# A change to a kernel

A Trainium2 kernel in Tile. Each change is traced through the code before it is run; then its result is given, and at the end why.

## The inputs

From the reference program:

~~~python
kernel_name = 'mk_adaln_d1_jaxref_r8_563a82'
_drawn_inputs = setup_inputs
def setup_inputs(seed: int=0):
    np.random.seed(seed)
    _w = jnp.asarray
    def _L0_attn_setup():
        import jax, jax.numpy as jnp
        import numpy as np
        D_HEAD = 64
        MASK_FILL = -1000000.0
        key = jax.random.key(seed)
        ks = jax.random.split(key, 5)
        batch, seq, d_model, n_heads, d_head = (4, 256, 128, 16, D_HEAD)
        bound_qkv = float(np.sqrt(6.0 / (d_model + n_heads * d_head)))
        bound_out = float(np.sqrt(6.0 / (d_head + n_heads * d_model)))
        return {'resid': jax.random.normal(ks[0], (batch, seq, d_model), dtype=jnp.float32), 'W_Q': jax.random.uniform(ks[1], (d_model, n_heads, d_head), jnp.float32, -bound_qkv, bound_qkv), 'W_K': jax.random.uniform(ks[2], (d_model, n_heads, d_head), jnp.float32, -bound_qkv, bound_qkv), 'W_V': jax.random.uniform(ks[3], (d_model, n_heads, d_head), jnp.float32, -bound_qkv, bound_qkv), 'W_out': jax.random.uniform(ks[4], (d_head, n_heads, d_model), jnp.float32, -bound_out, bound_out), 'b_out': jnp.zeros((d_model,), dtype=jnp.float32)}
    _L0_attn_in = _L0_attn_setup()
    def _L0_ffn_setup():
        import jax, jax.numpy as jnp
        import numpy as np
        from jax import lax
        D = 128
        H = 512
        E = 8
        TOPK = 2
        key = jax.random.key(seed)
        ks = jax.random.split(key, 7)
        s = 0.02
        return {'x': jax.random.normal(ks[0], (2, 256, D), dtype=jnp.float32), 'W1': jax.random.normal(ks[1], (E, D, H), dtype=jnp.float32) * s, 'b1': jnp.zeros((E, H), dtype=jnp.float32), 'W2': jax.random.normal(ks[2], (E, H, D), dtype=jnp.float32) * s, 'b2': jnp.zeros((E, D), dtype=jnp.float32), 'Wr': jax.random.normal(ks[3], (D, E), dtype=jnp.float32) * s, 'br': jnp.zeros((E,), dtype=jnp.float32)}
    _L0_ffn_in = _L0_ffn_setup()
    _L0_c = _w((lambda *s: np.random.randn(*s).astype(np.float32) * 0.05)(16, 128))
    _L0_wmod = _w((lambda *s: np.random.randn(*s).astype(np.float32) * 0.05)(128, 6 * 128) * 128 ** (-0.5))
    _d = {'L0_attn_resid': _L0_attn_in['resid'], 'L0_attn_W_Q': _L0_attn_in['W_Q'], 'L0_attn_W_K': _L0_attn_in['W_K'], 'L0_attn_W_V': _L0_attn_in['W_V'], 'L0_attn_W_out': _L0_attn_in['W_out'], 'L0_attn_b_out': _L0_attn_in['b_out'], 'L0_ffn_W1': _L0_ffn_in['W1'], 'L0_ffn_b1': _L0_ffn_in['b1'], 'L0_ffn_W2': _L0_ffn_in['W2'], 'L0_ffn_b2': _L0_ffn_in['b2'], 'L0_ffn_Wr': _L0_ffn_in['Wr'], 'L0_ffn_br': _L0_ffn_in['br'], 'L0_c': _L0_c, 'L0_wmod': _L0_wmod}
    _x0 = _d['L0_attn_resid']
    _d['L0_attn_resid'] = jax.random.normal(jax.random.fold_in(jax.random.key(seed), 1), (16, 512, 128), dtype=_x0.dtype)
    del _x0
    return _d
def setup_inputs(seed=0):
    import zlib
    import numpy as np
    out = dict(_drawn_inputs(seed))
    spreads = {'L0_attn_b_out': (0.0, 0.338),
     'L0_ffn_b1': (0.0, 0.8),
     'L0_ffn_b2': (0.0, 0.487),
     'L0_ffn_br': (0.0, 0.46)}
    factors = {'L0_attn_W_Q': 8.0,
     'L0_attn_W_K': 8.0,
     'L0_attn_W_V': 4.134,
     'L0_attn_W_out': 4.081,
     'L0_ffn_W1': 5.97,
     'L0_ffn_W2': 5.39,
     'L0_ffn_Wr': 3.655}
    for name, (base, spread) in spreads.items():
        noise = np.random.default_rng([zlib.crc32(name.encode()), seed]).standard_normal(out[name].shape)
        drawn = base * np.exp(spread * noise) if base else spread * noise
        out[name] = jnp.asarray(drawn.astype(out[name].dtype))
    for name, factor in factors.items():
        out[name] = (out[name] * factor).astype(out[name].dtype)
    return out
~~~

## The kernel

This version passes the check below. Parts that the changes do not touch are left out, as marked.

~~~python
from contextlib import ExitStack
import concourse.bass as bass
import concourse.tile as tile
from concourse import mybir
from concourse._compat import with_exitstack
from concourse.bass import ts
from concourse.masks import make_causal_mask, make_identity
FP = mybir.dt.float32
I32 = mybir.dt.int32
AF = mybir.ActivationFunctionType
ALU = mybir.AluOpType
AX = mybir.AxisListType
P = 128
# ... lines 14 to 16 left out
def kernel_body(
    ctx: ExitStack,
    tc: tile.TileContext,
    resid: bass.AP,
    w_q: bass.AP,
    w_k: bass.AP,
    w_v: bass.AP,
    w_out: bass.AP,
    b_out: bass.AP,
    w1: bass.AP,
    b1: bass.AP,
    w2: bass.AP,
    b2: bass.AP,
    w_r: bass.AP,
    b_r: bass.AP,
    c: bass.AP,
    wmod: bass.AP,
    out: bass.AP,
):
    nc = tc.nc
    B, S, D = resid.shape
    NH, DH = w_q.shape[1:]
    E, _, HID = w1.shape
    assert D == P and 2 * DH == P and S == 512 and NH == 16 and E == 8
    NT = S // P
    NP = NH // 2
    VH = 2 if NH * DH > 512 else 1
# ... lines 44 to 50 stand in the diff
    NO_ROW = 1 << 24
    def tiles_after(g, elements):
        return 2 * elements * S // TT[g] + E - 1
    NST = [tiles_after(g, len(members)) for g, members in enumerate(GROUPS)]
    FRESH = [S // n for n in TT]
    ROWW = HID + NHC * D + D + NHC
    QSCALE = 1.0 / float(DH) ** 0.5
    const = ctx.enter_context(tc.tile_pool(name="const", bufs=1))
    work = ctx.enter_context(tc.tile_pool(name="work", bufs=2))
    small = ctx.enter_context(tc.tile_pool(name="small", bufs=3))
    ring = ctx.enter_context(tc.tile_pool(name="ring", bufs=4, space=bass.MemoryType.PSUM))
    def banks(name):
        return ring.tile([P, 2, 512], FP, tag="ring", name=name)
    def bank(name):
        return banks(name)[:, 0, :]
    rt = ctx.enter_context(tc.tile_pool(name="rt", bufs=1))
    dram = ctx.enter_context(tc.tile_pool(name="dram", bufs=1, space=bass.MemoryType.DRAM))
    ET = mybir.EngineType
    in_order = tc.manual_schedule(engines={ET.PE, ET.DVE, ET.Activation, ET.SP})
    in_order.__enter__()
    class Pinned:
        last, free = None, []
        def behind(self, ins, others):
            for other in others:
                tc.add_manual_dep(
                    ins,
# ... lines 77 to 94 left out
    x_tiles = {}
# ... lines 96 to 98 left out
        x_tiles[b] = x
    load_x(0)
    wmod_sb = work.tile([P, 6, D], FP, tag="pT", name="wmod_sb")
# ... lines 102 to 109 left out
    wo_sb = const.tile([P, NP, D], FP, name="wo_sb")
# ... lines 111 to 113 left out
    bo_sb = const.tile([P, D], FP, name="bo_sb")
# ... lines 115 to 121 left out
    ident = const.tile([P, P], FP, name="ident")
# ... lines 123 to 129 left out
    nc.scalar.activation(sg, c_sb, AF.Exp, scale=-1.0)
# ... lines 131 to 133 left out
    ps = bank("ps_scT")
# ... lines 135 to 137 left out
    ps = bank("ps_mod")
    for k, j in enumerate((0, 1)):
        nc.tensor.matmul(ps[:, k * B : (k + 1) * B], wmod_sb[:, j, :], scT, start=True, stop=True)
    modT = const.tile([P, 2, B], FP, name="modT")
    nc.vector.tensor_copy(modT.rearrange("p k b -> p (k b)"), ps[:, : 2 * B])
    nc.vector.tensor_scalar_add(modT[:, 1, :], modT[:, 1, :], 1.0)
    ps = bank("ps_gate")
# ... lines 145 to 158 left out
    ps = bank("ps_ss")
# ... lines 160 to 164 left out
    def gate_rows(b, k, name):
        ps = bank(f"ps_{name}_{b}")
        nc.tensor.matmul(ps[:, :D], ident[:, b : b + 1].to_broadcast([P, P]), gate_full[:, k * D : (k + 1) * D], start=True, stop=True)
        g = small.tile([P, D], FP, tag="gate", name=f"{name}_{b}", bufs=2)
        def copy():
            nc.scalar.copy(g, ps[:, :D])
            return g
        return copy
    gates = {}
    def gate_a(b):
        copy = gate_rows(b, 0, "ga")
        evictions.append(lambda: gates.update({b: copy()}))
    ps = bank("ps_b1")
# ... lines 178 to 180 left out
    wall = dram.tile([E * P, ROWW], FP, name="wall")
# ... lines 182 to 209 left out
    after = const.tile([P, P], FP, name="after")
# ... lines 211 to 231 left out
    evictions = []
    def layernorm(b, which, half_of):
        x = x_tiles[b]
        n = f"{b}_{which}"
        if half_of == 0:
            mv = small.tile([P, NT, nc.vector.BN_AGGR_DIM], FP, tag="mv", name=f"mv_{n}", bufs=2)
            rstd = small.tile([P, NT], FP, tag="rstd", name=f"rstd_{n}", bufs=2)
            xn = work.tile([P, NT, D], FP, tag="xn", name=f"xn_{n}")
            xn_tiles[b, which] = (xn, mv, rstd)
        xn, mv, rstd = xn_tiles[b, which]
        st = small.tile([P, 2, nc.vector.BN_STATS_DIM], FP, tag="st", name=f"st_{n}_{half_of}", bufs=2)
# ... lines 243 to 247 left out
            nc.vector.tensor_scalar_add(rstd, mv[:, :, 1], EPS)
    def deviation(b, which):
        _, _, rstd = xn_tiles[b, which]
        gpsimd.tensor_tensor(rstd, rstd, half, ALU.pow)
    def normalise(b, which, half_of):
        xn, mv, rstd = xn_tiles[b, which]
        for t in range(2 * half_of, 2 * half_of + 2):
            nc.vector.tensor_scalar(
                xn[:, t, :], x_tiles[b][:, t, :], mv[:, t, 0:1], rstd[:, t : t + 1], ALU.subtract, ALU.mult
            )
    def transposed(b, hT):
        xn, _, _ = xn_tiles.pop((b, 0))
# ... lines 260 to 267 stand in the diff
        ps = bank(f"ps_row_{b}")
        nc.tensor.matmul(ps[:, : 2 * D], ident[:, b : b + 1].to_broadcast([P, P]), shift_scale, start=True, stop=True)
        row = small.tile([P, 2 * D], FP, tag="row", name=f"row_{b}", bufs=2)
        row_tiles[b] = row
        evictions.append(lambda: nc.scalar.copy(row, ps[:, : 2 * D]))
    h2 = {}
    h2_rows = {b: dram.tile([S, D], FP, name=f"h2_rows_{b}") for b in range(B)}
    x_rows = {b: dram.tile([S, D], FP, name=f"x_rows_{b}") for b in range(B)}
    def in_rows(a):
        return a.rearrange("(t p) d -> p t d", p=P)
    def kept(a):
        return a.rearrange("(p t) d -> p t d", p=P)
    offs = {}
    def offset(b):
        _, mv, rstd = xn_tiles[b, 1]
        offs[b] = small.tile([P, NT], FP, tag="off", name=f"off_{b}", bufs=2)
        nc.vector.scalar_tensor_tensor(offs[b], mv[:, :, 0], -1.0, rstd, ALU.mult, ALU.mult)
    def second_norm(b):
        x = x_tiles[b]
        xn, _, rstd = xn_tiles.pop((b, 1))
        row = row_tiles.pop(b)
        off = offs.pop(b)
        for t in range(NT):
            gpsimd.tensor_scalar(
                xn[:, t, :], x[:, t, :], rstd[:, t : t + 1], off[:, t : t + 1], ALU.mult, ALU.add
            )
        full = [P, NT, D]
# ... lines 295 to 302 stand in the diff
    zT_tiles = {}
    pT_tiles = {}
    p_tiles = {}
    def project_qk(b, n):
        ps = banks(f"ps_qk_{b}_{n}")
        nc.tensor.matmul(ps[:, 0, :], wq_sb[:, ts(n, P)], hT1[b], start=True, stop=True)
        nc.tensor.matmul(ps[:, 1, :], wk_sb[:, ts(n, P)], hT1[b], start=True, stop=True)
        qk = work.tile([P, 2, S], FP, tag="qk", name=f"qk_{b}_{n}")
        qk_tiles[b, n] = qk
        evictions.append(lambda: nc.scalar.copy(qk, ps))
    def project_v(b, vh, half_of):
        if half_of == 0:
            v_tiles[b, vh] = work.tile([P, NT, VW], FP, tag="v", name=f"v_{b}_{vh}")
        v = v_tiles[b, vh]
        ps = banks(f"ps_v_{b}_{vh}_{half_of}")
        for k in range(2):
            t = 2 * half_of + k
            nc.tensor.matmul(ps[:, k, :], hT1[b][:, ts(t, P)], wv_sb[:, ts(vh, VW)], start=True, stop=True)
        evictions.append(lambda: nc.scalar.copy(v[:, 2 * half_of : 2 * half_of + 2, :], ps))
    def evict():
        while evictions:
            evictions.pop(0)()
    def scores(b, n, tiles):
        qk = qk_tiles[b, n]
        ps = banks(f"sc_{b}_{n}_{tiles[0]}")
        width = sum((i + 1) * P for i in tiles)
        p = work.tile([P, 2, width], FP, tag=f"p_{tiles[0]}", name=f"p_{b}_{n}_{tiles[0]}")
        off = 0
# ... lines 331 to 340 left out
    def masked_max(b, n, i):
        ps, p, r = p_tiles[b, n, i]
# ... lines 343 to 346 left out
        for j in range(2):
            nc.vector.tensor_tensor_reduce(
# ... lines 349 to 351 left out
                scale=-QSCALE,
# ... lines 353 to 357 left out
    def exps(b, n, i):
        _, p, r = p_tiles[b, n, i]
        nmax, den, _ = stats[b, n, i]
# ... lines 361 to 364 left out
    def divide(b, n, i):
        _, p, r = p_tiles[b, n, i]
        _, den, rden = stats.pop((b, n, i))
        nc.vector.reciprocal(rden, den)
        for j in range(2):
            gpsimd.tensor_scalar(p[:, j, r], p[:, j, r], rden[:, j : j + 1], 1.0, ALU.mult, ALU.mult)
    def transposes(b, n, tiles):
        if tiles[0] == NT - 1:
            pT_tiles[b, n] = work.tile([P, 2, NT, S], FP, tag="pT", name=f"pT_{b}_{n}")
        pT = pT_tiles[b, n]
        ps = banks(f"ps_pT_{b}_{n}_{tiles[0]}")
        copies = []
        off = 0
        for i in tiles:
            _, p, r = p_tiles.pop((b, n, i))
            at = r.start
            for j in range(2):
                for t in range(i + 1):
                    nc.tensor.transpose(
                        ps[:, j, off + t * P : off + (t + 1) * P], p[:, j, at + t * P : at + (t + 1) * P], ident
                    )
            copies.append((i, off))
            off += (i + 1) * P
        def copy():
            for i, off in copies:
                nc.vector.tensor_copy(
                    pT[:, :, : i + 1, ts(i, P)],
# ... lines 392 to 401 stand in the diff
                    ps[j * DH : (j + 1) * DH, t * P : S],
                    v[:, t, col + j * DH : col + (j + 1) * DH],
                    pT[:, j, t, t * P : S],
                    start=(t == 0),
                    stop=(t == NT - 1),
                )
        zT = work.tile([P, S], FP, tag="zT", name=f"zT_{b}_{n}", bufs=NP + 2)
        zT_tiles[b, n] = zT
        return lambda: nc.scalar.copy(zT, ps)
    def attend(cur, prev, nxt, beside=None):
        beside = beside or {}
        def do(what):
            for task in beside.get(what, ()):
                task()
        if cur:
            scores(*cur, (3,))
            scores(*cur, (2,))
            scores(*cur, (1, 0))
            for i in (3, 2):
                masked_max(*cur, i)
                exps(*cur, i)
        if prev:
# ... lines 424 to 429 stand in the diff
                masked_max(*cur, i)
                exps(*cur, i)
            divide(*cur, 2)
        if prev:
            z_copy()
        do("a")
        if cur:
            divide(*cur, 1)
        do("b")
        if cur:
            divide(*cur, 0)
            copy = transposes(*cur, (3,))
        do("units")
        if cur:
            copy()
# ... lines 445 to 453 stand in the diff
    def project_out(b, half_of):
        ps = bank(f"ps_o_{b}_{half_of}")
        attn_out[b, half_of] = ps
        for t in range(2 * half_of, 2 * half_of + 2):
            for n in range(NP):
                nc.tensor.matmul(
                    ps[:, ts(t % 2, D)],
                    zT_tiles[b, n][:, ts(t, P)],
                    wo_sb[:, n, :],
                    start=(n == 0),
                    stop=(n == NP - 1),
                )
    def projected(b, half_of):
        if half_of == 0:
            attn_sum[b] = work.tile([P, NT, D], FP, tag="o", name=f"o_{b}", bufs=1)
        ps = attn_out.pop((b, half_of))
        nc.vector.tensor_tensor(
# ... lines 471 to 476 stand in the diff
    def attended(b, half_of):
        x = x_tiles[b][:, 2 * half_of : 2 * half_of + 2, :]
        o = attn_sum[b][:, 2 * half_of : 2 * half_of + 2, :]
        gpsimd.tensor_tensor(o, o, gates[b].unsqueeze(1).to_broadcast([P, 2, D]), ALU.mult)
        gpsimd.tensor_tensor(x, x, o, ALU.add)
    logit_banks = {}
    def logits(b):
        ps = bank(f"ps_r_{b}")
        for t in range(NT):
            nc.tensor.matmul(ps[:, ts(t, E)], hT2[b][:, ts(t, P)], wr_sb, start=True, stop=True)
        logit_banks[b] = ps
    more = const.tile([P, B * NT, E], FP, name="more")
    weight = const.tile([P, 2, B * NT], FP, name="weight")
    chosen_by = {}
    def weights(b):
        ps = logit_banks.pop(b)
        lg = small.tile([P, NT, E], FP, tag="lg", name=f"lg_{b}", bufs=2)
        top = small.tile([P, NT, 8], FP, tag="top", name=f"top_{b}", bufs=2)
        wt, sel = (small.tile([P, NT, E], FP, tag=what, name=f"{what}_{b}", bufs=2) for what in ("wt", "sel"))
        chosen_by[b] = wt, sel
        full = [P, NT, E]
        ps3 = ps[:, : NT * E].rearrange("p (t e) -> p t e", e=E)
        nc.vector.tensor_tensor(lg, ps3, br_sb.unsqueeze(1).to_broadcast(full), ALU.add)
        for t in range(NT):
            nc.vector.max(top[:, t, :], lg[:, t, :])
        nc.vector.tensor_tensor(wt, lg, top[:, :, 0:1].to_broadcast(full), ALU.subtract)
        nc.vector.tensor_tensor(sel, lg, top[:, :, 1:2].to_broadcast(full), ALU.is_ge)
        nc.scalar.activation(wt, wt, AF.Exp)
    def share(b):
        wt, sel = chosen_by[b]
# ... lines 507 to 516 left out
        ps = bank(f"ps_hT2_{b}")
# ... lines 518 to 520 left out
    def in_parts(b, **parts):
        return {name: (lambda f=f, a=a: f(b, *a)) for name, (f, *a) in parts.items()}
    def starting(b):
        return in_parts(
            b,
            ln0=(layernorm, 0, 0),
            ln1=(layernorm, 0, 1),
            dev=(deviation, 0),
            norm0=(normalise, 0, 0),
            norm1=(normalise, 0, 1),
            hT=(first_hT,),
            v0=(project_v, 0, 0),
            v1=(project_v, 0, 1),
        )
    def finishing(b):
        return in_parts(
            b,
            ga=(gate_a,),
            o0=(project_out, 0),
            o1=(project_out, 1),
            add0=(projected, 0),
            add1=(projected, 1),
            x0=(attended, 0),
            x1=(attended, 1),
            row=(modulation_rows,),
            ln0=(layernorm, 1, 0),
            ln1=(layernorm, 1, 1),
# ... lines 548 to 553 stand in the diff
            share=(share,),
        )
    class Group:
        def __init__(self, g):
            def state(name, shape):
                t = rt.tile(shape, FP, tag=f"{name}_{g}", name=f"{name}_{g}")
                nc.gpsimd.memset(t, 0.0)
                return t
            self.room = state("room", [P, E])
            self.at = state("at", [P, E])
            self.ends = state("ends", [P, 1 + len(GROUPS[g]) * E])
            self.step = state("step", [P, len(GROUPS[g]), E])
            nc.gpsimd.memset(self.step[:, :, : E - 1], 1.0)
            nc.gpsimd.memset(self.step[:, :, E - 1 :], 1.0 - E)
    groups = [Group(g) for g in range(len(GROUPS))]
# ... lines 569 to 572 left out
    rows_of = {}
    def route(b):
        g = GROUP_OF[b]
        G = groups[g]
        i = b - GROUPS[g][0]
        at = slice(b * NT, (b + 1) * NT)
        full, both = [P, NT, E], [P, 2, NT, E]
        tiles = {}
        def tmp(name, shape, dtype=FP, bufs=1):
            tiles[name] = rt.tile(shape, dtype, tag=name, name=f"{name}_{b}", bufs=bufs)
            return tiles[name]
        def choose():
            wt, sel = chosen_by[b]
# ... lines 586 to 602 left out
        def count():
            ps = tiles["ps"] = bank(f"ps_count_{b}")[:, : E * (NT + 1)]
# ... lines 605 to 608 left out
        def rank():
            pos = tmp("upto", [P, E, NT + 1])
            nc.vector.tensor_copy(pos.rearrange("p e t -> p (e t)"), tiles["ps"])
            tiles["pos"] = pos[:, :, :NT].rearrange("p e t -> p t e")
            tiles["now"] = pos[:, :, NT]
        def extend():
# ... lines 615 to 640 left out
        def place():
# ... lines 642 to 645 left out
            nc.vector.tensor_tensor(pos, pos, tiles["to_new"].unsqueeze(1).to_broadcast(full), ALU.add)
            nc.vector.tensor_tensor(pos, pos, room, ALU.add)
        def pick():
            wt, _ = chosen_by.pop(b)
            chosen = tiles["chosen"]
            part = tmp("part", both)
            pos = tiles["pos"]
            nc.vector.tensor_tensor(part, chosen, pos.unsqueeze(1).to_broadcast(both), ALU.mult)
            where = tmp("where", [P, 2, NT])
            nc.vector.tensor_reduce(where, part, AX.X, ALU.add)
            slots_of[b] = tmp("slot", [P, 2, NT], I32, bufs=2)
            nc.vector.tensor_copy(slots_of[b], where)
            nc.vector.tensor_tensor(part, chosen, wt.unsqueeze(1).to_broadcast(both), ALU.mult)
            nc.vector.tensor_reduce(weight[:, :, at], part, AX.X, ALU.add)
        def carry_on():
            new = tiles["new"]
            kept_on = tmp("kept_on", [P, E])
            nc.vector.scalar_tensor_tensor(kept_on, new, 0.0, tiles["back"], ALU.is_equal, ALU.mult)
            nc.vector.tensor_tensor(G.at, tiles["to_new"], tiles["now"], ALU.add)
            nc.vector.tensor_tensor(G.at, G.at, kept_on, ALU.add)
            nc.vector.scalar_tensor_tensor(G.room, new, float(TT[g]), tiles["lack"], ALU.mult, ALU.subtract)
        def experts():
            past = tmp(f"past_{g}", [P, len(GROUPS[g]), E])
            flat = "p i e -> p (i e)"
            nc.vector.scalar_tensor_tensor(
                past.rearrange(flat), G.ends[:, 1:], tile_of, G.step.rearrange(flat), ALU.is_le, ALU.mult
# ... lines 672 to 681 stand in the diff
        if b == GROUPS[g][-1]:
            parts["experts"] = experts
        return parts
    def scattering(b):
        g = GROUP_OF[b]
        rows = [work.tile([P, NT, D + 1], FP, tag="rows", name=f"rows_{b}_{r}") for r in range(2)]
        for r in range(2):
            nc.sync.dma_start(out=rows[r][:, :, :D], in_=kept(h2_rows[b]))
        yield
        for r in range(2):
            gpsimd.iota(
                rows[r].bitcast(I32)[:, :, D],
                pattern=[[1, NT]],
                base=((b - GROUPS[g][0]) * 2 + r) * S,
                channel_multiplier=NT,
            )
            for t in range(NT):
                ins = gpsimd.call(
                    "indirect_dma_start",
                    True,
                    out=hs[g],
                    out_offset=bass.IndirectOffsetOnAxis(ap=slots_of[b][:, r, t : t + 1], axis=0),
                    in_=rows[r][:, t, :],
                    in_offset=None,
                )
                tc.declare_no_dep(ins.ins, group=f"scatter_{g}", reason="rows of their own")
                tc.add_to_no_dep_group(f"scatter_{g}", ins.ins)
                scattered.setdefault(g, []).append(ins.ins)
                yield
    def behind_all(ins, others, reason):
        for other in others:
            tc.add_manual_dep(
                ins,
                other.name,
                mybir.DependencyInfo(mybir.DependencyClass.Sync, mybir.DependencyReason.DATA),
                reason=reason,
# ... lines 718 to 738 stand in the diff
        for j in range(2):
            if k + j < len(TILES):
                g, s = TILES[k + j]
                load = nc.sync.dma_start(
                    out=row_blocks[k][:, j, : C[g]],
                    in_=hs[g][s * TT[g] : (s + 1) * TT[g], :].rearrange("(p c) d -> p c d", c=C[g]),
                )
                if s == 0:
                    behind_all(load.ins, scattered[g], "rows of slots")
    to_rows = {}
    def slot_rows(k):
        g, _ = TILES[k]
        h = row_blocks[k // 2 * 2][:, k % 2]
        ps = bank(f"ps_hs_{k}")
        for c in range(C[g]):
            nc.tensor.transpose(ps[:, ts(c, P)], h[:, c, :D], ident)
        hT = work.tile([P, TT[g]], FP, tag="hT1", name=f"hsT_{k}")
        nc.vector.tensor_copy(hT, ps[:, : TT[g]])
        to_rows[k] = small.tile([P, C[g]], I32, tag="to_rows", name=f"to_rows_{k}", bufs=16)
        nc.vector.tensor_copy(to_rows[k], h.bitcast(I32)[:, : C[g], D])
        return hT
    def slot_hidden(k, hT):
        n = TT[TILES[k][0]]
        wts = slot_weights(k)
        hid = work.tile([P, NHC, n], FP, tag="p_3", name=f"hid_{k}")
        ps = banks(f"ps_h_{k}")
# ... lines 765 to 777 left out
        ps = bank(f"ps_e_{k}")
# ... lines 779 to 795 left out
    sent = {}
    fetched_by = []
    def slot_send(k):
        g, _ = TILES[k]
        sent[k] = []
        for c in range(C[g]):
            ins = gpsimd.call(
# ... lines 803 to 805 left out
                out_offset=bass.IndirectOffsetOnAxis(ap=to_rows[k][:, c : c + 1], axis=0),
                in_=y_blocks[k // YB][:, k % YB, c, :],
                in_offset=None,
                bounds_check=2 * len(GROUPS[g]) * S - 1,
                oob_is_err=False,
            )
            sent[k].append(ins.ins)
            tc.declare_no_dep(ins.ins, group=f"result_{g}", reason="rows of their own")
            tc.add_to_no_dep_group(f"result_{g}", ins.ins)
            for fetch_ins in fetched_by:
                tc.declare_no_dep(ins.ins, fetch_ins, reason="rows of elements that are complete")
    def slots():
        n = len(TILES)
        hT = {0: slot_rows(0)}
        hid = {}
        for k in range(n + 1):
            if k % 2 == 0 and k + 6 < n:
                slot_load(k + 6)
            if k < n:
                hid[k] = slot_hidden(k, hT.pop(k))
            if k + 1 < n:
                hT[k + 1] = slot_rows(k + 1)
            if k > 1:
# ... lines 829 to 844 stand in the diff
            ins = gpsimd.dma_start(out=got, in_=rows).ins
            for k, sends in sent.items():
                if k < tiles_after(0, i + 1):
                    behind_all(ins, sends, "rows of this element")
                else:
                    for send in sends:
# ... lines 851 to 874 stand in the diff
        m = min(3, E - e)
        if m <= 0:
            return
        wts = work.tile([P, 3, ROWW], FP, tag="pT", name=f"dense_w_{e}_{len(blocks)}")
        for j in range(m):
            nc.sync.dma_start(out=wts[:, j, :], in_=wall[(e + j) * P : (e + j + 1) * P, :])
        dense_blocks.append(wts)
    def dense_hidden(e, wts, hT):
        halves = []
        for k in range(0, NHC, 2):
            hid = work.tile([P, 2, S], FP, tag=("qk", "p_3")[k // 2], name=f"dense_hid_{e}_{k}")
            halves.append(hid)
            ps = banks(f"ps_dh_{e}_{k}")
            for j in range(2):
                nc.tensor.matmul(ps[:, j, :], wts[:, ts(k + j, P)], hT, start=True, stop=True)
            for j in range(2):
                at = ROWW - NHC + k + j
                nc.scalar.activation(hid[:, j, :], ps[:, j, :], AF.Gelu, bias=wts[:, at : at + 1])
        return halves
    def dense_out(e, wts, hid, wt, y):
        ps = bank(f"ps_de_{e}")
        for t in range(NT):
            for k in range(NHC):
                nc.tensor.matmul(
                    ps[:, ts(t, D)],
                    hid[k // 2][:, k % 2, ts(t, P)],
# ... lines 901 to 904 left out
        o = work.tile([P, NT, D], FP, tag="xn", name=f"dense_o_{e}")
# ... lines 906 to 916 left out
    def dense(b, hT, x, wt):
        gb = gate_rows(b, 1, "gb")()
# ... lines 919 to 923 left out
        for e in range(E + 1):
            if e < E:
                hid[e] = dense_hidden(e, dense_blocks[e // 3][:, e % 3, :], hT)
            if e > 0:
                dense_out(e - 1, dense_blocks[(e - 1) // 3][:, (e - 1) % 3, :], hid.pop(e - 1), wt, y)
# ... lines 929 to 932 left out
        nc.vector.tensor_tensor(y, y, gb.unsqueeze(1).to_broadcast([P, NT, D]), ALU.mult)
        nc.vector.tensor_tensor(y, y, x, ALU.add)
        nc.sync.dma_start(out=in_rows(out[b]), in_=y)
    def dense_rest(b):
        h = work.tile([P, NT, D], FP, tag="hT1", name=f"rest_h_{b}")
        nc.sync.dma_start(out=h, in_=kept(h2_rows[b]))
        x = work.tile([P, NT, D], FP, tag="x", name=f"rest_x_{b}", bufs=3)
        nc.sync.dma_start(out=x, in_=in_rows(out[b]))
        hT = work.tile([P, S], FP, tag="hT2", name=f"rest_hT_{b}", bufs=1)
        ps = bank(f"ps_rest_{b}")
        for t in range(NT):
            nc.tensor.transpose(ps[:, ts(t, P)], h[:, t, :], ident)
        nc.scalar.copy(hT, ps)
        for _ in dense(b, hT, x, more[:, b * NT : (b + 1) * NT, :]):
            pass
    routes = {}
    scatters = []
    def take(tasks, n):
        for _ in range(n):
            if next(tasks, tasks) is tasks:
# ... lines 953 to 958 stand in the diff
    BESIDE = {
        0: dict(units="f.ga f.o0", a="r.extend", b="r.place", c="r.pick r.carry f.add0", last="rows"),
        1: dict(units="f.o1", a="s.ln0", c="f.x0 s.ln1 1 f.add1", last="f.x1 s.dev"),
        2: dict(units="v0 f.row", a="s.norm0", b="s.norm1", c="2 f.ln0"),
# ... lines 963 to 971 stand in the diff
        if n == 0 and b + 1 < B and b + 1 not in x_tiles:
# ... lines 973 to 993 stand in the diff
                    of, name = word.split(".")
# ... lines 995 to 1041 stand in the diff
    nc.vector.tensor_scalar(most, most, 0.0, None, ALU.is_gt)
    ps = bank("ps_most")
    nc.tensor.matmul(ps[:, 0:1], ones, most, start=True, stop=True)
    some = const.tile([P, 1], I32, name="some")
    nc.vector.tensor_copy(some, ps[:, 0:1])
    with tc.If(nc.values_load(some[0:1, 0:1], min_val=0, max_val=P) > 0):
        for b in range(B):
            dense_rest(b)
_INS = [
    "L0_attn_resid",
    "L0_attn_W_Q",
    "L0_attn_W_K",
    "L0_attn_W_V",
# ... lines 1055 to 1065 left out
_OUTS = [((16, 512, 128), "float32")]
def kernel(**inputs):
# ... lines 1068 to 1074 left out
    for name in _INS:
        a = _np.ascontiguousarray(inputs[name])
        arrays[f"in_{name}_dram"] = a
        args.append(nc.dram_tensor(f"in_{name}_dram", a.shape, _mybir.dt.from_np(a.dtype), kind="ExternalInput").ap())
    for i, (shape, dtype) in enumerate(_OUTS):
        dt = _mybir.dt.from_np(_np.dtype(dtype))
        args.append(nc.dram_tensor(f"out_{i}_dram", shape, dt, kind="ExternalOutput").ap())
# ... lines 1082 to 1084 left out
    got = tuple(r.results[0][f"out_{i}_dram"] for i in range(len(_OUTS)))
    return got[0]
~~~

## The check

Each version is built for the chip and then run in the instruction-level simulator with its race detector on. The run must end, and the outputs must be finite and agree with the reference within bounds. A version can fail by a data race, a semaphore race, a deadlock, NaN or inf, wrong values, a read of memory that it has not written, or a refusal by the build. The simulator fills memory that was never written with NaN and refuses most reads of bytes that still belong to an earlier tile. Tile gives a tile its slot at its first write; tiles of one tag take their slots in the order in which the code first writes them, while other ready work may be reordered; a deadlock over slots is found when the kernel is built.

## Change 1, to the kernel above

~~~diff
--- before.py
+++ after.py
@@ -44,7 +44,7 @@
     VW = NH * DH // VH
     NHC = HID // P
     LAST = B - 1
-    GROUPS = [list(range(0, B - 2)), [B - 2, B - 1]]
+    GROUPS = [list(range(0, B - 1)), [B - 1]]
     GROUP_OF = {b: g for g, members in enumerate(GROUPS) for b in members}
     TT = [256, 128]
     C = [n // P for n in TT]
@@ -260,8 +260,10 @@
         ps = bank(f"ps_hT_{b}")
         for t in range(NT):
             nc.tensor.transpose(ps[:, ts(t, P)], xn[:, t, :], ident)
-        nc.scalar.activation(
-            hT, ps, AF.Identity, bias=modT[:, 0, b : b + 1], scale=modT[:, 1, b : b + 1]
+        evictions.append(
+            lambda: nc.scalar.activation(
+                hT, ps, AF.Identity, bias=modT[:, 0, b : b + 1], scale=modT[:, 1, b : b + 1]
+            )
         )
     row_tiles = {}
     def modulation_rows(b):
@@ -295,8 +297,9 @@
         gpsimd.tensor_tensor(xn, xn, row[:, D:].unsqueeze(1).to_broadcast(full), ALU.mult)
         gpsimd.tensor_tensor(xn, xn, row[:, :D].unsqueeze(1).to_broadcast(full), ALU.add)
         h2[b] = xn
-        nc.sync.dma_start(out=kept(x_rows[b]), in_=x)
-        nc.sync.dma_start(out=kept(h2_rows[b]), in_=xn)
+    def store(b):
+        nc.sync.dma_start(out=kept(x_rows[b]), in_=x_tiles[b])
+        nc.sync.dma_start(out=kept(h2_rows[b]), in_=h2[b])
     hT1 = {}
     v_tiles = {}
     qk_tiles = {}
@@ -392,10 +395,11 @@
                     ps[:, :, off : off + (i + 1) * P].rearrange("p j (t q) -> p j t q", q=P),
                 )
         return copy
-    def z(b, n):
+    def z(b, n, ps=None):
         v, pT = v_tiles[b, n // (NP // VH)], pT_tiles.pop((b, n))
         col = n % (NP // VH) * P
-        ps = bank(f"ps_z_{b}_{n}")
+        if ps is None:
+            ps = bank(f"ps_z_{b}_{n}")
         for t in range(NT):
             for j in range(2):
                 nc.tensor.matmul(
@@ -424,6 +428,7 @@
             z_copy = z(*prev)
         if nxt:
             project_qk(*nxt)
+        do("early")
         if cur:
             divide(*cur, 3)
             for i in (1, 0):
@@ -445,9 +450,11 @@
         evict()
         do("c")
         if cur:
-            copies = transposes(*cur, (2,)), transposes(*cur, (1, 0))
-            for copy in copies:
-                copy()
+            copy_2 = transposes(*cur, (2,))
+            do("late")
+            copy_10 = transposes(*cur, (1, 0))
+            copy_2()
+            copy_10()
         do("last")
     hT2 = {}
     attn_out = {}
@@ -471,6 +478,26 @@
             attn_sum[b][:, 2 * half_of : 2 * half_of + 2, :],
             ps[:, : 2 * D].rearrange("p (t d) -> p t d", d=D),
             bo_sb.unsqueeze(1).to_broadcast([P, 2, D]),
+            ALU.add,
+        )
+    def last_out(pairs):
+        if "last" not in attn_out:
+            attn_out["last"] = banks("ps_o_last")
+        for n in pairs:
+            for t in range(NT):
+                nc.tensor.matmul(
+                    attn_out["last"][:, 0, ts(t, D)],
+                    zT_tiles[LAST, n][:, ts(t, P)],
+                    wo_sb[:, n, :],
+                    start=(n == 0 and t == 0),
+                    stop=(n == NP - 1 and t == NT - 1),
+                )
+    def last_projected():
+        attn_sum[LAST] = work.tile([P, NT, D], FP, tag="o", name=f"o_{LAST}", bufs=1)
+        nc.vector.tensor_tensor(
+            attn_sum[LAST],
+            attn_out.pop("last")[:, 0, :].rearrange("p (t d) -> p t d", d=D),
+            bo_sb.unsqueeze(1).to_broadcast([P, NT, D]),
             ALU.add,
         )
     attn_sum = {}
@@ -548,6 +575,7 @@
             dev=(deviation, 1),
             off=(offset,),
             norm=(second_norm,),
+            store=(store,),
             hT=(second_hT,),
             lg=(logits,),
             wt=(weights,),
@@ -672,10 +700,12 @@
             )
             expert = tmp("expert", [P, 1])
             nc.vector.tensor_reduce(expert, past.rearrange(flat), AX.X, ALU.add)
-            ps = bank(f"ps_expert_{g}")
-            nc.tensor.matmul(ps[:1, : NST[g]], expert, ident[:, : NST[g]], start=True, stop=True)
+            row_of = tmp("row_of", [P, 1], I32)
+            nc.vector.tensor_scalar_mul(row_of, expert, float(P))
+            in_dram = dram.tile([NST[g], 1], I32, name=f"row_of_{g}")
+            nc.sync.dma_start(out=in_dram, in_=row_of[: NST[g]])
             rows_of[g] = rt.tile([1, NST[g]], I32, tag=f"rows_of_{g}", name=f"rows_of_{g}")
-            nc.vector.tensor_scalar_mul(rows_of[g], ps[:1, : NST[g]], float(P))
+            nc.sync.dma_start(out=rows_of[g], in_=in_dram.rearrange("s o -> o s"))
         parts = dict(
             choose=choose, count=count, rank=rank, extend=extend, place=place, pick=pick, carry=carry_on
         )
@@ -718,21 +748,24 @@
             )
     TILES = [(g, s) for g in range(len(GROUPS)) for s in range(NST[g])]
     blocks = {}
-    def weight_block(k):
-        blocks[k] = work.tile([P, 3, ROWW], FP, tag="pT", name=f"wexp_{k}")
-        for j in range(3):
-            if 3 * k + j < len(TILES):
-                g, s = TILES[3 * k + j]
-                row = nc.values_load(
-                    rows_of[g][0:1, s : s + 1],
-                    engines=(ET.SP,),
-                    min_val=0,
-                    max_val=(E - 1) * P,
-                    skip_runtime_bounds_check_because="the expert's number is clamped",
-                )
-                nc.sync.dma_start(out=blocks[k][:, j, :], in_=wall[bass.ds(row, P), :])
+    WB = 3
+    AHEAD = 2 * WB
+    def weight_load(k):
+        if k >= len(TILES):
+            return
+        if k < AHEAD and k % WB == 0:
+            blocks[k // WB] = work.tile([P, WB, ROWW], FP, tag="pT", name=f"wexp_{k // WB}")
+        g, s = TILES[k]
+        row = nc.values_load(
+            rows_of[g][0:1, s : s + 1],
+            engines=(ET.SP,),
+            min_val=0,
+            max_val=(E - 1) * P,
+            skip_runtime_bounds_check_because="the expert's number is clamped",
+        )
+        nc.sync.dma_start(out=slot_weights(k), in_=wall[bass.ds(row, P), :])
     def slot_weights(k):
-        return blocks[k // 3][:, k % 3, :]
+        return blocks[k % AHEAD // WB][:, k % WB, :]
     row_blocks = {}
     def slot_load(k):
         row_blocks[k] = work.tile([P, 2, max(C), D + 1], FP, tag=("p_2", "p_1")[k // 2 % 2], name=f"hrow_{k}")
@@ -829,16 +862,15 @@
                 slot_send(k - 2)
             if k > 0:
                 slot_out(k - 1, hid.pop(k - 1))
-            if k % 3 == 0 and 0 < k and k + 3 < n:
-                weight_block(k // 3 + 1)
+                weight_load(k - 1 + AHEAD)
             yield k
         slot_send(n - 1)
     got_tiles = {}
     def fetch(b):
         g = GROUP_OF[b]
         i = b - GROUPS[g][0]
-        x = work.tile([P, NT, D], FP, tag="zT", name=f"x2_{b}", bufs=NP + 2)
-        nc.sync.dma_start(out=x, in_=kept(x_rows[b]))
+        if g == 0:
+            fetch_x(b)
         got = work.tile([P, 2, NT, D], FP, tag="v", name=f"got_{b}")
         rows = ys[g][2 * i * S : 2 * (i + 1) * S, :].rearrange("(r p t) d -> p r t d", r=2, p=P)
         if g == 0:
@@ -851,24 +883,43 @@
                         tc.declare_no_dep(ins, send, reason="rows of elements that are not complete")
             fetched_by.append(ins)
         else:
-            ins = nc.sync.dma_start(out=got, in_=rows).ins
-            for k, sends in sent.items():
-                if TILES[k][0] == g:
-                    behind_all(ins, sends, "rows of this element")
-        got_tiles[b] = x, got
-    def combine(b):
-        x, got = got_tiles.pop(b)
-        gb = gate_rows(b, 1, "gb")()
+            for t in range(0, NT, 2):
+                ins = nc.sync.dma_start(out=got[:, :, t : t + 2, :], in_=rows[:, :, t : t + 2, :]).ins
+                for k, sends in sent.items():
+                    if TILES[k][0] == g:
+                        behind_all(ins, sends, "rows of this element")
+        got_tiles[b] = got
+    x2 = {}
+    def fetch_x(b):
+        x2[b] = work.tile([P, NT, D], FP, tag="zT", name=f"x2_{b}", bufs=NP + 2)
+        nc.sync.dma_start(out=x2[b], in_=kept(x_rows[b]))
+    def combine(b, width=NT):
+        x, got = x2.pop(b), got_tiles.pop(b)
+        gb = gates.pop((b, "gb"))
         y = work.tile([P, NT, D], FP, tag="zT", name=f"y_{b}", bufs=NP + 2)
-        for t in range(NT):
-            i = b * NT + t
-            nc.scalar.activation(y[:, t, :], got[:, 0, t, :], AF.Identity, scale=weight[:, 0, i : i + 1])
-            nc.vector.scalar_tensor_tensor(
-                y[:, t, :], got[:, 1, t, :], weight[:, 1, i : i + 1], y[:, t, :], ALU.mult, ALU.add
-            )
-        nc.vector.tensor_tensor(y, y, gb.unsqueeze(1).to_broadcast([P, NT, D]), ALU.mult)
-        (gpsimd if b == LAST - 1 else nc.vector).tensor_tensor(y, y, x, ALU.add)
-        nc.sync.dma_start(out=in_rows(out[b]), in_=y)
+        results[b] = y
+        for t in range(0, NT, width):
+            part = slice(t, t + width)
+            for u in range(t, t + width):
+                i = b * NT + u
+                nc.scalar.activation(y[:, u, :], got[:, 0, u, :], AF.Identity, scale=weight[:, 0, i : i + 1])
+            for u in range(t, t + width):
+                i = b * NT + u
+                nc.vector.scalar_tensor_tensor(
+                    y[:, u, :], got[:, 1, u, :], weight[:, 1, i : i + 1], y[:, u, :], ALU.mult, ALU.add
+                )
+            nc.vector.tensor_tensor(
+                y[:, part], y[:, part], gb.unsqueeze(1).to_broadcast([P, width, D]), ALU.mult
+            )
+            nc.vector.tensor_tensor(y[:, part], y[:, part], x[:, part], ALU.add)
+            if width < NT:
+                nc.sync.dma_start(out=in_rows(out[b])[:, part], in_=y[:, part])
+    results = {}
+    def gate_b(b):
+        copy = gate_rows(b, 1, "gb")
+        evictions.append(lambda: gates.update({(b, "gb"): copy()}))
+    def put(b):
+        nc.sync.dma_start(out=in_rows(out[b]), in_=results.pop(b))
     dense_blocks = []
     def dense_block():
         e = 3 * len(dense_blocks)
@@ -953,6 +1004,7 @@
                 return
     for part in starting(0).values():
         part()
+        evict()
     project_qk(0, 0)
     evict()
     pairs = [(b, n) for b in range(B) for n in range(NP)]
@@ -963,9 +1015,21 @@
         3: dict(units="v1", a="f.ln1", c="2", last="f.dev"),
         4: dict(units="s.hT", a="f.off", c="f.norm"),
         5: dict(units="f.hT", c="1"),
-        6: dict(units="f.lg s.v0", c="f.wt 2"),
-        7: dict(units="n.count s.v1", a="f.share", b="n.choose", c="n.rank"),
+        6: dict(units="f.lg s.v0", c="f.wt 2", last="f.store"),
+        7: dict(units="s.v1 n.count", a="f.share", b="n.choose", c="n.rank"),
     }
+    BESIDE_LAST = {
+        0: dict(units="f.ga f.o0 f.o1", a="r.extend", b="r.place",
+                c="r.pick r.carry f.add0 f.x0 f.add1 f.x1", last="rows"),
+        1: dict(units="v0 f.row", a="f.ln0", b="f.ln1", c="2", last="f.dev"),
+        2: dict(units="v1", a="f.off", c="f.norm 1", last="f.store"),
+        3: dict(units="f.hT e.ga", c="3"),
+        4: dict(units="f.lg e.row", c="f.wt 2", last="rows"),
+        5: dict(units="n.count", a="f.share", b="n.choose", c="n.rank"),
+        6: dict(a="n.extend", b="n.place", c="n.pick n.carry 3", last="n.experts"),
+        7: dict(early="o012", units="o3", late="o4", c="5", last="o56"),
+    }
+    ends = finishing(LAST)
     for at, (b, n) in enumerate(pairs):
         prev = pairs[at - 1] if at else None
         nxt = pairs[at + 1] if at + 1 < len(pairs) else None
@@ -973,21 +1037,25 @@
             load_x(b + 1)
         if (b, n) == (0, 2):
             lay_out()
-        if n == 7 and b:
+        if n == (7 if b < LAST else 5) and b:
             routes[b - 1] = route(b - 1)
         known = {
             "s": starting(b + 1) if b + 1 < B else {},
             "f": finishing(b - 1) if b else {},
             "n": routes.get(b - 1, {}),
             "r": routes.get(b - 2, {}),
+            "e": ends,
         }
         beside = {}
-        for where, words in BESIDE[n].items():
+        for where, words in (BESIDE if b < LAST else BESIDE_LAST)[n].items():
             for word in words.split():
                 if word in ("v0", "v1"):
                     tasks = [lambda b=b, k=int(word[1]): project_v(b, 1, k)]
                 elif word == "rows":
-                    tasks = [lambda b=b: scatters.append(scattering(b - 2)) or next(scatters[-1])] * (b > 1)
+                    of = b - 1 if (b, n) == (LAST, 4) else b - 2
+                    tasks = [lambda of=of: scatters.append(scattering(of)) or next(scatters[-1])] * (b > 1)
+                elif word[0] == "o":
+                    tasks = [lambda ns=word[1:]: last_out([int(n) for n in ns])]
                 elif word.isdigit():
                     tasks = [lambda k=int(word): take(scatters[-1], k)] * (b > 1)
                 else:
@@ -995,47 +1063,49 @@
                     tasks = [known[of].pop(name)] if name in known[of] else []
                 beside.setdefault(where, []).extend(tasks)
         attend((b, n), prev, nxt, beside)
-        if n == 0 and b == LAST:
-            routes[b - 2].pop("experts")()
-    weight_block(0)
-    slot_load(0)
-    slot_load(2)
-    attend(None, pairs[-1], None)
-    slot_load(4)
-    ends = finishing(LAST)
-    for name in "ga o0 o1 add0 x0 add1 x1".split():
-        ends.pop(name)()
-        evict()
+    for k in range(WB):
+        weight_load(k)
+    for k in (0, 2, 4):
+        slot_load(k)
+    z(*pairs[-1], attn_out["last"][:, 1, :])()
+    last_out([NP - 1])
+    for k in range(WB, AHEAD):
+        weight_load(k)
+    last_projected()
+    ends.pop("x0")()
+    ends.pop("x1")()
     steps = {
-        0: ["row", "ln0", "ln1"], 1: ["dev"], 2: ["off", "norm"], 4: ["hT"], 6: ["lg"], 7: ["wt"], 8: ["share"],
+        1: ["ln0", "ln1"], 2: ["dev"], 3: ["off", "norm"], 5: ["store"], 6: ["hT"], 8: ["lg"], 9: ["wt"],
+        10: ["share"],
     }
     steps = {at: [ends[name] for name in names] for at, names in steps.items()}
-    for k, part in enumerate(routes[LAST - 1].values()):
-        steps.setdefault(k, []).append(part)
     routes[LAST] = route(LAST)
     for k, part in enumerate(routes[LAST].values()):
-        steps.setdefault(9 + k, []).append(part)
+        steps.setdefault(11 + k, []).append(part)
     for at in slots():
         evict()
-        if at == 0:
-            weight_block(1)
         for part in steps.pop(at, ()):
             part()
-        if at in (6, 18):
-            scatters.append(scattering(LAST - 1 if at == 6 else LAST))
+        if at == 20:
+            scatters.append(scattering(LAST))
             next(scatters[-1])
-        if at > 6 and at != 18:
+        if at > 21:
             take(scatters[-1], 1)
         b, part = divmod(at - tiles_after(0, 1) - 4, S * 2 // TT[0])
-        if 0 <= b < len(GROUPS[0]):
+        if 0 <= b < LAST:
             if part == 0:
                 fetch(b)
+            if part == 2:
+                gate_b(b)
             if part == 3:
                 combine(b)
-    for b in GROUPS[1]:
-        fetch(b)
-    for b in GROUPS[1]:
-        combine(b)
+        if part == 0 and 0 < b <= LAST:
+            put(b - 1)
+    fetch_x(LAST)
+    gate_b(LAST)
+    evict()
+    fetch(LAST)
+    combine(LAST, 2)
     in_order.__exit__(None, None, None)
     most = small.tile([P, 1], FP, tag="rd", name="most", bufs=2)
     nc.vector.tensor_reduce(most, more.rearrange("p t e -> p (t e)"), AX.X, ALU.max)
~~~

### Trace

1. Hunks in order.
- `GROUPS` becomes 0..14 and [15]. This moves `NST`, `TILES`, `hs`/`ys` sizes and bounds.
- `transposed` queues its ACT copy in `evictions`.
- `store(b)` is split from `second_norm`.
- `z` takes an optional `ps`.
- `attend` gains "early" and "late".
- `last_out`/`last_projected` use one ring tile, bank 0, tag "o".
- `experts` sends row numbers through a DRAM tile.
- `weight_load` reloads one third of a "pT" block per slot.
- `fetch`, `fetch_x`, `combine`, `gate_b` and `put` are split.
- `BESIDE_LAST`, the tail and `steps` are new.

2. Group sizes. `tiles_after(0, 15)` = 2·15·512/256+7 = 67, and group 1 gives 1024/128+7 = 15, so there are 82 tiles. `expert` puts a tile on a partition and 67 ≤ 128. The `past` tile is [P,15,8], a few bytes larger. The send bound `2 * len(GROUPS[g]) * S - 1` follows the group. Tile 66 (g0) and tile 67 (g1, s=0) share `slot_load(66)`, and each `j` uses its own `TT` and `C`. That load is issued at k=60.

3. Is `hT` written before it is read? For b+1, `s.hT` is in units at n=4 and `evict()` follows in the same `attend`. At the start, `part()` is followed by `evict()`, so v0 comes after the copy. The lambda closes over its own `hT`, `ps` and `b`.

4. `store`. Normally norm is at n=4, hT at n=5 and store at n=6. `x_tiles[b]` stays in x for longer. Its slot is wanted by the `load_x` two elements on, issued at the next n=0, behind the store on SP. The xn slots: xn(b+1,0) is first written at n=2, xn(b-1,1) at n=4, and the next element's at n=2 follows the store. `store` reads `h2[b]` after `second_hT`. The body of `second_hT` is left out, so whether it removes the entry cannot be read. Nothing printed removes it.

5. Scatter counts. Normal: 1+2+2+1+2 = 8. For 13 in the last element: rows at n=0, then 2, 1, 3, 2 = 8. At n=4, `last="rows"` takes of = 14, whose h2 rows are stored at n=2. `slots_of[14]` comes from `n.pick` at n=6, then 3, then 5 at n=7 = 8. All of `scattered[0]` therefore exists before `slot_load(0)` reaches `behind_all`.

6. Route order for 14. In `attend`, the order is a, b, units, c. At n=5: share, choose, count, rank. At n=6: extend, place, pick, carry, experts. Element 13 finishes carry at n=0, so `G` and the bufs=1 temporaries are free. `experts` exists since 14 is `GROUPS[0][-1]`.

7. Ring pressure at (15, 0). Before `evict()`, the live tiles are ps_qk, ps_pT_3, ps_ga, ps_o0 and ps_o1: five against four slots. Can o1's first write be starved? A slot is freed by ACT's copy of ps_qk or DVE's `copy()` of ps_pT_3. Both stand later in the text, but on other queues, and depend only on matmuls before o1. Nothing ahead of them on ACT or DVE reads o1 or later PE work. PE waits and then goes on, so no cycle forms from the printed lines. The other sets hold at most four (n=1: qk, pT3, v, row; n=3: qk, pT3, hT2, ga; n=4: qk, pT3, lg, row).

8. Ring at (15, 7). `nxt` is None. `o012` first writes ps_o_last; later tiles are pT3, pT2 and pT10, four in all. `copy_2` stands in the code after the transposes into pT10, which still fits. The next ring tile is `slot_rows(0)`, after `last_projected` has read bank 0 and the z copy has read bank 1. Even strict rotation reaches the old slot after its last reader.

9. Accumulation in `last_out`. The start flag is only at n=0, t=0. The Trainium skill's PSUM page says a first_mm clears bits of the whole bank over the quadrants written. The t=1..3 writes at n=0 then find clear bits and overwrite, and n=1..7 add. Four ranges of 128 columns fill 512. z(15,7) starts in bank 1, another zero region, so bank 0's bits survive. Order of n: 0-2, 3, 4, 5-6, 7. zT(15,6) is copied by `z_copy()` before "last", and zT(15,7) before `last_out([NP - 1])`. Each is ready.

10. `experts` through DRAM. `row_of` is SBUF I32 written by DVE, whole multiples of 128, exact. The DMA takes [67,1] to DRAM, and the second reads it as [1,67]. The DMA page demands a completion wait between a writing and a reading DMA. Both name the tracked tile `in_dram`, so the dependency yields a semaphore. The source is written on all P. The group 1 version at step 18 follows that read, and its first `values_load` is at k=62.

11. Weights. `blocks[0]` takes the pT slot of (15,6), already read by z in `attend` 7. `blocks[1]` is first written by `weight_load(3)` after z(15,7). In `slots`, k=1 loads tile 6 into blocks[0] third 0 after `slot_out(0)`; k=40 loads 45 into blocks[1] third 0, where 39 has just finished; k=76 loads 81; k=77 returns. Tiles 0..5 are loaded ahead. Write-after-read is on the same tile and tracked.

12. Last element. `e.ga` and `e.row` run at n=3 and n=4, evicted there. `x0` and `x1` read `gates[15]` and both halves of `attn_sum`. Steps: norm 3, store 5, hT 6, lg 8, wt 9, share 10, choose 11, pick 16, experts 18. Rows are read at 20 and scatters run 22..29.

13. Results. Fetch of b is at 15+4b, needing tiles below 11+4b; sends have reached 13+4b. b=14: 71, gate 73, `evict()` then combine 74, put 75, within 82. For LAST, `fetch_x`, `gate_b` and `evict()` precede combine. Both halves of `got` stand behind all group 1 sends. Width 2 writes output ranges 0:2 and 2:4, each once. The zT tag has ten slots for x2 and y.

14. Weighing. No certain fault was found. The thinnest points are the five ring tiles at (15, 0), closed by the copies sitting on independent queues, and the unseen `second_hT`. The riskiest new access is the shared accumulation bank, closed by `start=(n == 0 and t == 0)`. The forecast is a pass.

Verdict before the run: it passes the check (chance of passing: 77 in 100).

### Result

The version passed the check. It also gave the right result on a Trainium2 chip.

## Why change 1 passed

A near version read memory that it had not written, or went out of bounds:

~~~text
RuntimeError: Attempt to read data for sbuf tensor hT1_0_253 (id: 53) accessed memory that's uninitialized
~~~

From that version to this one:

~~~diff
--- before.py
+++ after.py
@@ -490,6 +490,6 @@
                     zT_tiles[LAST, n][:, ts(t, P)],
                     wo_sb[:, n, :],
-                    start=(n == 0),
-                    stop=(n == NP - 1),
+                    start=(n == 0 and t == 0),
+                    stop=(n == NP - 1 and t == NT - 1),
                 )
     def last_projected():
@@ -1005,4 +1005,5 @@
     for part in starting(0).values():
         part()
+        evict()
     project_qk(0, 0)
     evict()
~~~

The edit behind the message is the one that puts the ScalarE write of `hT` into `evictions`. Until that list is emptied, `hT1[0]` has no writer, yet `starting` runs `v0` and `v1` directly after `hT`, and `project_v` reads `hT1[b][:, ts(t, P)]`. In the first element no `attend` stands between them. The added `evict()` inside `for part in starting(0).values():` issues the copy before `v0` reads it.

The near version lacks that line. Its only `evict()` there comes after `project_qk(0, 0)`, so the matmuls of `v0` are issued ahead of any write of the tile. The message names `hT1_0_253` as uninitialized, which is the tile of element 0. The message does not name the reader; it is likely the first matmul of `project_v`. The near version also differs in the flags of `last_out`, on which the message says nothing. With `start=(n == 0)` each later `t` would clear the bits of the whole bank, so that at n=1 the columns of t=0..2 would be overwritten and lose their n=0 term, by the rule that step 9 cites. This second fault is inferred and was not shown by a run.

For later elements `s.hT` stands in `units` at n=4, `attend` calls `evict()` after the units, and `s.v0` follows only at n=6. The rule comes from the check: a version can fail by a read of memory that it has not written. The code gives the order, because a dependency can only be traced to a write that has already been issued.

The trace in hindsight. The forecast was right. Step 3 decided it: it named the deferred copy, its readers, and the `evict()` after each part that puts the first element's copy before v0. Recounted and found to hold: 67 + 15 = 82 tiles, eight scatters for each of elements 13 and 14, the tile 67 load at k=62, and fetch, gate, combine and put of element 14 at 71, 73, 74 and 75. Step 4 rested on the left-out `second_hT`; step 7 rested on slots being freed by work on other queues. The pass settles both for the build and the simulator, and the chip result was right too.

To carry over. When a tile's only write is moved into a deferred list, find every caller that reads the tile, the prologue included, and check that the list is emptied before the first read is issued.
